# Selective-scan cross block with top-2 routed and shared expert feed-forward

A Trainium2 kernel in raw Bass, and a series of changes to it. Each change is traced through the code, then its result is given.

PE runs the convolution, the projections and the state sums. ScalarE evaluates the activations and the decays, GpSimd forms the scan inputs, and VectorE runs the scan, in two halves indexed by `th`. The gated result is turned into `yT_ps`, added to `x_sb`, normalised into `xh`, turned again into `xhT` and sent through a sigmoid router that picks two experts for each token. PE, ScalarE and VectorE then run the shared expert and the routed experts, the latter on rows held in `ring`, and VectorE sums the weighted results into `o_sb`. Eight PSUM banks are reused under many names, and `xh`, `xhT` and `o_sb` are views of the `soft` buffers. Only counting semaphores order the engines.

## The inputs

The reference program's inputs, by name, type and shape:

~~~text
x: float32 [4, 256, 256]
ctx_1024: float32 [4, 256, 128]
L0_xattn_in_proj_w: float32 [256, 128]
L0_xattn_conv_w: float32 [256, 1, 4]
L0_xattn_conv_b: float32 [256]
L0_xattn_x_proj_w: float32 [40, 256]
L0_xattn_dt_proj_w: float32 [256, 8]
L0_xattn_dt_proj_b: float32 [256]
L0_xattn_A_log: float32 [256, 16]
L0_xattn_D: float32 [256]
L0_ffn_gate_w: float32 [256, 16]
L0_ffn_expert_bias: float32 [16]
L0_ffn_shared_gate_w: float32 [256, 128]
L0_ffn_shared_up_w: float32 [256, 128]
L0_ffn_shared_down_w: float32 [128, 256]
L0_ffn_experts_gate_up: float32 [16, 256, 256]
L0_ffn_experts_down: float32 [16, 128, 256]
~~~

## The kernel

This version passes the check below. Parts that the changes do not touch are left out, as marked.

~~~python
from contextlib import ExitStack
import concourse.bass as bass
from concourse import mybir
import numpy as np
ALU = mybir.AluOpType
ACT = mybir.ActivationFunctionType
F32 = mybir.dt.float32
BF16 = mybir.dt.bfloat16
U32 = mybir.dt.uint32
AX_X = mybir.AxisListType.X
P = 128
LN2 = 0.6931471805599453
ATANH = (2.0000000012778267, 0.6666639578183403, 0.4002308285536912, 0.27970779753899433, 0.2818452560443701)
C4 = ATANH[4]
FACTORS = [(-r.real, r.imag ** 2) for r in np.roots(ATANH[::-1]) if r.imag > 0]
def block_kernel(nc, x, ctxT_in, inwT_in, taps_in, small_in, gu_in, dn_in, out):
    B, L, H = x.shape
    DM = ctxT_in.shape[0]
    K = taps_in.shape[1]
    E = gu_in.shape[1] - 1
    F = dn_in.shape[0]
    DI, NS, R = 256, 16, 8
    HB = DI // P
    LB = L // P
    NT = B * LB
    BH = 2
    TH = B // BH
    C = BH * L
    NBC = 2 * NS
    NPROJ = 3 * NBC + R
    TOPK = 2
    NJ = E + (TOPK * NT * P - E) // P
    SMALL = small_in.shape[1]
    assert C == 512 and DM == P and F == P and HB == 2 and LB == 2 and H == HB * P and NBC == 32
    EPS = 1e-5
    RING = 12
    BEHIND = 9
    HEAD = (6, 2)
    PE_HEAD = 6
    POOL_HEAD = (8, 2)
    WARM = (14, 12, 16, 9, 4, 6, 4, 5, 2)
    with ExitStack() as stack:
        def sb(name, shape, dt=F32):
            return stack.enter_context(nc.sbuf_tensor(name, shape, dt))
        def sem(name):
            return stack.enter_context(nc.semaphore(name))
        bank = [stack.enter_context(nc.psum_tensor(f"bank{i}", [P, 512], F32)) for i in range(8)]
        ctxT = sb("ctxT", [P, B, K - 1 + L])
        inwT = sb("inwT", [P, HB, P])
        cw_rep = sb("cw_rep", [P, HB, K, P])
# ... lines 51 to 54 left out
        def view(at, *dims):
            n = int(np.prod(dims))
            v = small[:, at:at + n]
            return v if len(dims) == 1 else v.rearrange(f"p (a b) -> p a b", a=dims[0])
# ... lines 59 to 89 left out
        yz = du_sb
        xh = soft["abs"][:].rearrange("p a h c -> p (a h c)").rearrange("p (t d) -> p t d", t=NT)
        xhT = soft["relu"][:].rearrange("p a h c -> p (a h c)").rearrange("p (k t q) -> p k t q", k=HB, t=NT)
        o_sb = soft["t"][:].rearrange("p a h c -> p (a h c)").rearrange("p (t d) -> p t d", t=NT)
        picked = [soft["s"], soft["v"]]
        rows = scan_in[:].rearrange("p a c -> p (a c)")[:, 0:NJ * H].rearrange("p (j d) -> p j d", j=NJ)
        xh_dram = nc.dram_tensor("xh_dram", [NT * P, H], F32).ap()
        YROWS = (1 + TOPK) * NT * P
        y_dram = nc.dram_tensor("y_dram", [YROWS + NJ * P, H], F32).ap()
        scoreT = dl_sb[0:E, :, :].rearrange("e a c -> e (a c)")
        score = sb("score", [P, NT, E])
        biased = sb("biased", [P, NT, E])
        top = sb("top", [P, NT, 8])
        topi = sb("topi", [P, NT, 8], U32)
        topf = sb("topf", [P, TOPK, NT])
        chosen = sb("chosen", [P, TOPK, NT, E])
        both = sb("both", [P, NT, E], BF16)
        prod = sb("prod", [P, TOPK, NT, E])
        raw_w = sb("raw_w", [P, TOPK, NT])
# ... lines 109 to 219 left out
        picked_second = [sem(f"picked_second{i}") for i in range(B)]
        weights_ready = sem("weights_ready")
        second_weighted = sem("second_weighted")
        targets_ready = sem("targets_ready")
        first_added = sem("first_added")
        xh_T = sem("xh_T")
        xh_c = sem("xh_c")
        logits = sem("logits")
        scored = sem("scored")
        score_T = sem("score_T")
        score_ready = sem("score_ready")
        route = sem("route")
        gu_made = sem("gu_made")
        silu_done = sem("silu_done")
        hm_ready = sem("hm_ready")
        h_T = sem("h_T")
        hT_ready = sem("hT_ready")
        down_done = sem("down_done")
        o_base = sem("o_base")
        o_ready = sem("o_ready")
        conv_ps = [bank[4], bank[5], bank[6], bank[7]]
        proj_ps = [bank[0], bank[1]]
        dtp_ps = [bank[2], bank[3], bank[4], bank[5]]
        y_ps = [bank[0], bank[1]]
        b_ps, c_ps = bank[2], bank[3]
        decay_ps = [[bank[6], bank[7]], [bank[4], bank[5]]]
        yT_ps = [bank[6], bank[7], bank[2], bank[3]]
        xhT_ps = [[bank[4], bank[5]], [bank[6], bank[7]]]
        logit_ps = [bank[0], bank[1]]
        score_ps = [bank[2], bank[3]]
        NTH = NT // TH
        def picked_rows(k):
            return picked[k][:].rearrange("p a h c -> p (a h c)").rearrange("p (t d) -> p t d", t=NT)
        def fetch_choice(engine, k):
            engine.wait_ge(y_out, 16 * NJ)
            for b in range(B):
                at = (1 + k) * NT * P + b * L
                engine.dma_start(picked_rows(k)[:, b * LB:(b + 1) * LB, :],
                                 y_dram[at:at + L, :].rearrange("(t p) d -> p t d", p=P)).then_inc((picked_first, picked_second)[k][b], 16)
        def act_stage(th, i, h):
            return th * 6 * HB + (HB * i + h + 1 if i < 2 else 2 * HB + 4 * h + i - 1)
        def dve_stage(th, i, h):
            return th * 4 * HB + (h + 1 if i == 0 else HB + 3 * h + i)
        block = stack.enter_context(nc.Block())
        @block.sync
        def _(sp):
            sp.dma_start(ctxT[:], ctxT_in).then_inc(in_first, 16)
            sp.dma_start(cw_rep[:], taps_in.partition_broadcast(P)).then_inc(in_taps, 16)
            sp.dma_start(x_sb[:], x.rearrange("b (t p) d -> p b t d", p=P)).then_inc(in_x, 16)
            sp.dma_start(gu_sb[:], gu_in).then_inc(in_ffn, 16)
            sp.dma_start(dn_sb[:], dn_in).then_inc(in_ffn, 16)
            for th in range(TH):
                sp.wait_ge(xh_ready[th], NTH)
                sp.dma_start(xh_dram[th * NTH * P:(th + 1) * NTH * P, :].rearrange("(t p) d -> p t d", p=P),
                             xh[:, th * NTH:(th + 1) * NTH, :]).then_inc(xh_out, 16)
            fetch_choice(sp, 0)
            for b in range(B):
                sp.wait_ge(o_ready, b + 1)
                sp.dma_start(out[b].rearrange("(t p) d -> p t d", p=P), o_sb[:, b * LB:(b + 1) * LB, :]).then_inc(out_done, 16)
            sp.wait_ge(out_done, 16 * B)
        @block.gpsimd
        def _(pool):
            nc.gpsimd.memset(ident[:], 0.0).then_inc(ident_zeroed, 1)
            nc.gpsimd.memset(minus_half[:], -0.5).then_inc(consts, 1)
            for i, c in enumerate((float(np.log(C4)), FACTORS[0][0], FACTORS[1][0])):
# ... lines 285 to 288 left out
            nc.gpsimd.iota(expert_no[:], [[1, E]], base=0, channel_multiplier=0,
                           allow_small_or_imprecise_dtypes=True).then_inc(consts, 1)
            nc.gpsimd.iota(count_up[:], [[1, P]], base=0, channel_multiplier=0,
                           allow_small_or_imprecise_dtypes=True).then_inc(consts_e, 1)
            nc.gpsimd.iota(block_no[:], [[P, NT]], base=0, channel_multiplier=0,
                           allow_small_or_imprecise_dtypes=True).then_inc(consts_e, 1)
            nc.gpsimd.iota(row_no[:], [[0, 1]], base=0, channel_multiplier=1,
                           allow_small_or_imprecise_dtypes=True).then_inc(consts_e, 1)
            nc.gpsimd.iota(block_t[:], [[NT, TOPK], [1, NT]], base=NT, channel_multiplier=0,
                           allow_small_or_imprecise_dtypes=True).then_inc(consts_e, 1)
# ... lines 299 to 314 left out
            def step_input(th):
                for h in range(HB):
                    pool.wait_ge(soft_dve, dve_stage(th, 3, h))
                    nc.gpsimd.tensor_tensor(dtu_sb[:, th, h, :], dt_sb[:, th, h, :], u_sb[:, th, h, :],
                                            ALU.mult).then_inc(dtu_ready, 1)
            def drive(th, j, q):
                pool.wait_ge(brep_copied, j + 1)
                for h in range(HB):
                    if not (isinstance(j, int) and j < 2):
                        pool.wait_ge(scanned, HB * j - 2 * HB + h + 1)
                    nc.gpsimd.tensor_tensor(dbu[:, q, h, :], dtu_sb[:, th, h, :], brep[:, q, :],
                                            ALU.mult).then_inc(dbu_ready, 1)
# ... lines 327 to 362 left out
        def _(act):
# ... lines 364 to 366 left out
            def make_u(k):
                th, h = divmod(k, HB)
                act.wait_ge(conv_done, k + 1)
                nc.scalar.activation(u_sb[:, th, h, :], conv_ps[k][:], ACT.Silu,
                                     bias=cb_sb[:, h:h + 1]).then_inc(u_ready, 1)
            def make_z(b):
                for h in range(HB):
                    t = b * HB + h
                    nc.scalar.activation(zs_sb[:, b // BH, h, (b % BH) * L:(b % BH + 1) * L], x_sb[:, b, h, :],
                                         ACT.Silu, bias=nmr[:, t:t + 1], scale=rstd[:, t:t + 1]).then_inc(z_ready, 1)
# ... lines 377 to 388 left out
            def absolute(th):
                for h in range(HB):
                    act.wait_ge(dtp_done, HB * th + h + 1)
                    nc.scalar.activation(soft["abs"][:, th, h, :], dtp_ps[th * HB + h][:], ACT.Abs,
                                         bias=db_sb[:, h:h + 1]).then_inc(abs_ready, 1)
            def first_exps(th):
                for h in range(HB):
                    act.wait_ge(abs_ready, HB * th + h + 1)
                    nc.scalar.activation(soft["s"][:, th, h, :], soft["abs"][:, th, h, :], ACT.Exp,
                                         scale=-1.0).then_inc(soft_act, 1)
                for h in range(HB):
                    act.wait_ge(soft_act, act_stage(th, 0, h))
                    nc.scalar.activation(soft["t"][:, th, h, :], soft["s"][:, th, h, :], ACT.Ln,
                                         bias=1.0, scale=0.5).then_inc(soft_act, 1)
            def second_exps(th, h):
                w = {n: v[:, th, h, :] for n, v in soft.items()}
                act.wait_ge(soft_dve, dve_stage(th, 0, h))
                nc.scalar.activation(w["s"], w["v"], ACT.Exp, scale=-1.0, bias=soft_c[:, 0:1]).then_inc(soft_act, 1)
                act.wait_ge(soft_act, act_stage(th, 2, h))
                nc.scalar.activation(w["t"], w["s"], ACT.Square, scale=1.0 / C4).then_inc(soft_act, 1)
                act.wait_ge(soft_act, act_stage(th, 3, h))
                nc.scalar.activation(w["abs"], w["t"], ACT.Square, bias=soft_c[:, 1:2]).then_inc(soft_act, 1)
                nc.scalar.activation(w["v"], w["t"], ACT.Square, bias=soft_c[:, 2:3]).then_inc(soft_act, 1)
# ... lines 412 to 417 left out
            def decay(th, n, j, q):
                first = isinstance(j, int) and j < 2
                act.wait_ge(brep_made, j + 1)
                if not first:
                    act.wait_ge(dbu_ready, HB * j - HB)
                nc.scalar.copy(brep[:, q, :], b_ps[:]).then_inc(brep_copied, 1)
                if first:
                    act.wait_ge(decay_zeroed, HB * (q + 1))
# ... lines 426 to 446 left out
                        decay(th, m * 2 + q, m * 2 + (th * NS + q), q)
            nc.scalar.preload_act_table(ACT.Sigmoid)
            def move_xhT(th):
                for k in range(HB):
                    act.wait_ge(xh_T, HB * th + k + 1)
                    nc.scalar.copy(xhT[:, k, th * NTH:(th + 1) * NTH, :].rearrange("p t q -> p (t q)"),
                                   xhT_ps[th][k][:]).then_inc(xh_c, 1)
            def sigmoid(th):
                act.wait_ge(logits, th + 1)
                nc.scalar.activation(scoreT[:, th * C:(th + 1) * C], logit_ps[th][0:E, :], ACT.Sigmoid).then_inc(scored, 1)
            def move_score(th):
                act.wait_ge(score_T, th + 1)
                nc.scalar.copy(score[:, th * NTH:(th + 1) * NTH, :].rearrange("p t e -> p (t e)"),
                               score_ps[th][:, 0:NTH * E]).then_inc(score_ready, 1)
            act.wait_ge(nmr_ready, 2)
            for t in range(NTH):
                nc.scalar.activation(xh[:, t, :], x_sb[:, t // LB, t % LB, :], ACT.Identity, bias=nmr[:, t:t + 1],
                                     scale=rstd[:, t:t + 1]).then_inc(xh_ready[0], 1)
            move_xhT(0)
            sigmoid(0)
            move_score(0)
            move_xhT(1)
            sigmoid(1)
            move_score(1)
            nc.scalar.preload_act_table(ACT.Silu)
            def gate(t):
                act.wait_ge(gu_made, t + 1)
                if t >= 2:
                    act.wait_ge(hm_ready, t - 1)
                nc.scalar.activation(sg[:, t % 2, :], bank[4 + t % 2][:, 0:F], ACT.Silu).then_inc(silu_done, 1)
            def move_hT(t):
                act.wait_ge(h_T, t + 1)
                if t >= 2:
                    act.wait_ge(down_done, t - 1)
                nc.scalar.copy(hT[:, t % 2, :], bank[6 + t % 2][:, 0:P]).then_inc(hT_ready, 1)
            for t in range(NT):
                gate(t)
# ... lines 484 to 486 left out
            def expert_gate(j, q):
                act.wait_ge(egu_made, j + 1)
                if not (isinstance(j, int) and j < 2):
                    act.wait_ge(ehm_ready, j - 1)
                nc.scalar.activation(sg[:, q, :], bank[2 + q][:, 0:F], ACT.Silu).then_inc(esilu_done, 1)
            def expert_hT(j, q):
                act.wait_ge(eh_T, j + 1)
                if not (isinstance(j, int) and j < 2):
                    act.wait_ge(edown_done, j - 1)
                nc.scalar.copy(hT[:, q, :], bank[4 + q][:, 0:P]).then_inc(ehT_ready, 1)
            def expert_y(j, q):
                act.wait_ge(edown_done, j + 1)
                nc.scalar.copy(rows[:, bass.ds(j, 1), :].rearrange("p a d -> p (a d)"), bank[6 + q][:, 0:H]).then_inc(y_moved, 1)
            expert_gate(0, 0)
            expert_gate(1, 1)
# ... lines 502 to 515 left out
            for t in range(NT):
                act.wait_ge(picked_second[t // LB], 16)
                nc.scalar.activation(picked_rows(1)[:, t, :], picked_rows(1)[:, t, :], ACT.Copy,
                                     scale=weight[:, 1, t:t + 1]).then_inc(second_weighted, 1)
        @block.vector
        def _(dve):
            dve.wait_ge(in_first, 32)
            dve.wait_ge(in_taps, 16)
            for h in range(HB):
                nc.vector.tensor_tensor(wkT[:, h, :, :], inwT[:, h, :].unsqueeze(1).to_broadcast([P, K, P]),
                                        cw_rep[:, h, :, :], ALU.mult).then_inc(taps_ready, 1)
            bn_count = [0]
            def stats(ts):
                for t in ts:
                    nc.vector.bn_stats(st6[:, t, :], x_sb[:, t // LB, t % LB, :]).then_inc(bn, 1)
                for i, t in enumerate(ts):
                    dve.wait_ge(bn, bn_count[0] + i + 1)
                    nc.vector.bn_aggr(mv[:, t, :], st6[:, t, :]).then_inc(bn, 1)
                bn_count[0] += 2 * len(ts)
                dve.wait_ge(bn, bn_count[0])
                nc.vector.tensor_scalar(ve[:, ts[0]:ts[-1] + 1], mv[:, ts[0]:ts[-1] + 1, 1], EPS, None,
                                        ALU.add).then_inc(var_ready, 1)
            dve.wait_ge(in_x, 16)
            stats(range(NT))
            dve.wait_ge(ident_ready, 1)
            idn = [ident[0:3 * NBC, q * NBC:(q + 1) * NBC] for q in range(3)]
            nc.vector.tensor_tensor(rowsel1[:], idn[0], idn[1], ALU.add).then_inc(rowsel1_ready, 1)
            dve.wait_ge(rowsel1_ready, 1)
            nc.vector.tensor_tensor(rowsel1[:], rowsel1[:], idn[2], ALU.add).then_inc(rowsel1_ready, 1)
            dve.wait_ge(rstd_ready, 1)
            nc.vector.scalar_tensor_tensor(out=nmr[:], in0=mv[:, :, 0], scalar=-1.0, in1=rstd[:],
                                           op0=ALU.mult, op1=ALU.mult).then_inc(nmr_ready, 1)
            dve.wait_ge(rowsel1_ready, 2)
            nc.vector.tensor_copy(rowsel[:], rowsel1[:].unsqueeze(2).to_broadcast([3 * NBC, NBC, P])).then_inc(rowsel_ready, 1)
            def copy_dl(th):
                dve.wait_ge(proj_done, th + 1)
                nc.vector.tensor_copy(dl_sb[3 * NBC:NPROJ, th, :], proj_ps[th][3 * NBC:NPROJ, :]).then_inc(dl_copied, 1)
            def split_bc(th):
                X = proj_ps[th][0:3 * NBC, :]
# ... lines 555 to 565 left out
            def relu(th):
                for h in range(HB):
                    dve.wait_ge(abs_ready, HB * th + h + 1)
                    nc.vector.tensor_scalar(soft["relu"][:, th, h, :], dtp_ps[th * HB + h][:], db_sb[:, h:h + 1], 0.0,
                                            ALU.add, ALU.max).then_inc(relu_ready, 1)
            def exponents(th):
                for h in range(HB):
                    dve.wait_ge(soft_act, act_stage(th, 1, h))
                    nc.vector.scalar_tensor_tensor(out=soft["v"][:, th, h, :], in0=soft["abs"][:, th, h, :], scalar=LN2,
                                                   in1=soft["t"][:, th, h, :], op0=ALU.add, op1=ALU.add).then_inc(soft_dve, 1)
            def step_size(th, h):
                w = {n: v[:, th, h, :] for n, v in soft.items()}
                dve.wait_ge(soft_act, act_stage(th, 5, h))
                for i, (n, m, (_, d)) in enumerate((("v", "s", FACTORS[1]), ("abs", "v", FACTORS[0]))):
                    nc.vector.scalar_tensor_tensor(out=w["v"], in0=w[n], scalar=d, in1=w[m],
                                                   op0=ALU.add, op1=ALU.mult).then_inc(soft_dve, 1)
                    dve.wait_ge(soft_dve, dve_stage(th, i + 1, h))
                dve.wait_ge(relu_ready, HB * th + h + 1)
                nc.vector.tensor_tensor(dt_sb[:, th, h, :], w["v"], w["relu"], ALU.add).then_inc(soft_dve, 1)
            def zero_decays(q):
                for h in range(HB):
                    nc.vector.memset(decay_ps[q][h][:].rearrange("p (b l) -> p b l", b=BH)[:, :, 0:1],
                                     0.0).then_inc(decay_zeroed, 1)
# ... lines 589 to 594 left out
            dve.wait_ge(a_exp, 1)
            nc.vector.tensor_scalar(A_sb[:], A_sb[:], -1.0, None, ALU.mult).then_inc(a_ready, 1)
            exponents(0)
            split_bc(1)
            step_size(0, 0)
            step_size(0, 1)
            relu(1)
            dve.wait_ge(relu_ready, HB * TH)
            zero_decays(1)
            def scan(j, q):
                first = isinstance(j, int) and j < 2
                for h in range(HB):
# ... lines 607 to 610 left out
                    nc.vector.tensor_tensor_scan(hst[:, h, :], decay_ps[q][h][:], dbu[:, q, h, :], 0.0,
                                                 ALU.mult, ALU.add).then_inc(scanned, 1)
                dve.wait_ge(crep_made, j + 1)
                for h in range(HB):
                    dve.wait_ge(scanned, HB * j + h + 1)
                    if not first:
                        dve.wait_ge(summed, HB * j - 2 * HB + h + 1)
                    nc.vector.tensor_tensor(hc[:, q, h, :], hst[:, h, :], c_ps[:], ALU.mult).then_inc(hc_ready, 1)
            def gate_y(th):
                dve.wait_ge(z_ready, NT)
                dve.wait_ge(summed, HB * NS * (th + 1))
                for h in range(HB):
                    nc.vector.tensor_tensor(yz[:, th, h, :], y_ps[h][:], zs_sb[:, th, h, :], ALU.mult).then_inc(yz_ready, 1)
            for th in range(TH):
                scan(th * NS, 0)
# ... lines 626 to 633 left out
                with dve.Fori(HEAD[th] // 2, NS // 2) as m:
                    for q in range(2):
                        scan(m * 2 + (th * NS + q), q)
            def residual(b):
                dve.wait_ge(yz_T, b + 1)
                xv = x_sb[:, b, :, :]
                nc.vector.tensor_tensor(xv, yT_ps[b][:].rearrange("p (t d) -> p t d", t=LB), xv, ALU.add).then_inc(x1_ready, 1)
            def norm(ts):
                for t in ts:
                    dve.wait_ge(rstd_ready, t // NTH + 2)
                    nc.vector.tensor_scalar(xh[:, t, :], x_sb[:, t // LB, t % LB, :], mv[:, t, 0:1], rstd[:, t:t + 1],
                                            ALU.subtract, ALU.mult).then_inc(xh_ready[1], 1)
            for b in range(BH):
                residual(b)
            dve.wait_ge(x1_ready, BH)
            stats(range(NTH))
            gate_y(TH - 1)
            dve.wait_ge(rstd_ready, 2)
            nc.vector.scalar_tensor_tensor(out=nmr[:, 0:NTH], in0=mv[:, 0:NTH, 0], scalar=-1.0, in1=rstd[:, 0:NTH],
                                           op0=ALU.mult, op1=ALU.mult).then_inc(nmr_ready, 1)
            for b in range(BH, B):
                residual(b)
            dve.wait_ge(x1_ready, B)
            stats(range(NTH, NT))
            norm(range(NTH, NT))
            step = [0]
            def link(ins):
                step[0] += 1
                ins.then_inc(route, 1)
                dve.wait_ge(route, step[0])
            def shared(t):
                dve.wait_ge(silu_done, t + 1)
                if t >= 2:
                    dve.wait_ge(h_T, t - 1)
                nc.vector.tensor_tensor(hm[:, t % 2, :], bank[4 + t % 2][:, F:2 * F], sg[:, t % 2, :],
                                        ALU.mult).then_inc(hm_ready, 1)
            for th in range(TH):
                ts = slice(th * NTH, (th + 1) * NTH)
                dve.wait_ge(score_ready, th + 1)
                link(nc.vector.tensor_tensor(biased[:, ts], score[:, ts], bias_sb.unsqueeze(1).to_broadcast([P, NTH, E]), ALU.add))
                for t in range(ts.start, ts.stop):
                    nc.vector.max(top[:, t, :], biased[:, t, :]).then_inc(route, 1)
                step[0] += NTH
                for t in range(ts.start, ts.stop):
                    dve.wait_ge(route, step[0] - ts.stop + t + 1)
                    nc.vector.max_index(topi[:, t, :], top[:, t, :], biased[:, t, :]).then_inc(route, 1)
                step[0] += NTH
                dve.wait_ge(route, step[0])
                link(nc.vector.tensor_copy(topf[:, :, ts], topi[:, ts, 0:TOPK].rearrange("p t k -> p k t")))
                for k in range(TOPK):
                    nc.vector.tensor_tensor(chosen[:, k, ts], expert_no[:].unsqueeze(1).to_broadcast([P, NTH, E]),
                                            topf[:, k, ts].unsqueeze(2).to_broadcast([P, NTH, E]), ALU.is_equal).then_inc(route, 1)
                step[0] += TOPK
                dve.wait_ge(route, step[0])
                nc.vector.tensor_tensor(both[:, ts], chosen[:, 0, ts], chosen[:, 1, ts], ALU.add).then_inc(both_ready, 1)
            flat = chosen[:].rearrange("p k t e -> p k (t e)")
            pflat = prod[:].rearrange("p k t e -> p k (t e)")
            dve.wait_ge(counted, 1)
            cnt = bank[3][:, NT * E:NT * E + E]
            link(nc.vector.tensor_tensor(full[:], cnt.unsqueeze(2).to_broadcast([P, E, NT]),
                                         block_no[:].unsqueeze(1).to_broadcast([P, E, NT]), ALU.is_gt))
            link(nc.vector.tensor_reduce(blocks_e[:], full[:], AX_X, ALU.add))
            shared(0)
            link(nc.vector.tensor_tensor_scan(upto[:], blocks_e[:], zeros_e[:], 0.0, ALU.add, ALU.add))
            link(nc.vector.tensor_tensor(base[:], upto[:], blocks_e[:], ALU.subtract))
            link(nc.vector.scalar_tensor_tensor(out=slot_e[:], in0=base[:].unsqueeze(1).to_broadcast([P, NT, E]),
                                                scalar=float(P), in1=bank[3][:, 0:NT * E].rearrange("p (t e) -> p t e", t=NT),
                                                op0=ALU.mult, op1=ALU.add))
            link(nc.vector.tensor_tensor(pflat, flat, slot_e[:].rearrange("p t e -> p (t e)").unsqueeze(1)
                                         .to_broadcast([P, TOPK, NT * E]), ALU.mult))
            link(nc.vector.tensor_reduce(slot_f[:], prod[:], AX_X, ALU.add))
            link(nc.vector.tensor_copy(slot_u[:], slot_f[:]))
            shared(1)
            link(nc.vector.tensor_scalar(slot_hi[:], slot_u[:], 7, None, ALU.logical_shift_right))
            link(nc.vector.tensor_scalar(slot_lo[:], slot_u[:], P - 1, None, ALU.bitwise_and))
            link(nc.vector.tensor_copy(hi_f[:], slot_hi[:]))
# ... lines 710 to 716 left out
            for k in range(TOPK):
                nc.vector.tensor_tensor(place[:, k], count_up[:].unsqueeze(1).to_broadcast([P, NT, P]),
                                        lo_f[:, k, :].unsqueeze(2).to_broadcast([P, NT, P]), ALU.is_equal).then_inc(base_ready, 1)
                if k == 0:
                    shared(3)
# ... lines 722 to 726 left out
            link(nc.vector.scalar_tensor_tensor(out=inv_f[:], in0=bank[3][:, 256 + 32:256 + 64], scalar=float(P), in1=inv_lo[:],
                                                op0=ALU.mult, op1=ALU.add))
            link(nc.vector.tensor_copy(inv_u[:], inv_f[:]))
            nc.vector.tensor_scalar(from_u[:], inv_u[:], NT * P - 1, None, ALU.bitwise_and).then_inc(tokens_ready, 1)
            link(nc.vector.tensor_reduce(expert_f[:], past, AX_X, ALU.add))
            link(nc.vector.tensor_scalar(expert_g[:], expert_f[:], float(E - 1), 1.0, ALU.min, ALU.add))
            nc.vector.tensor_copy(expert_u[:], expert_g[:]).then_inc(experts_ready, 1)
            shared(5)
            def open_o(i):
                dve.wait_ge(down_done, 2 * i + 2)
                nc.vector.tensor_tensor(o_sb.rearrange("p t d -> p (t d)")[:, i * 512:(i + 1) * 512], bank[i][:],
                                        x_sb[:].rearrange("p b t d -> p (b t d)")[:, i * 512:(i + 1) * 512],
                                        ALU.add).then_inc(o_base, 1)
            open_o(0)
            shared(6)
            open_o(1)
            shared(7)
            open_o(2)
            open_o(3)
# ... lines 746 to 749 left out
            def move_rows(j, q):
                dve.wait_ge(rows_T, j + 1)
                if not (isinstance(j, int) and j < 2):
                    dve.wait_ge(egu_made, j - 1)
                nc.vector.tensor_copy(rowsT[:, q, :, :], bank[q][:, 0:H].rearrange("p (k s) -> p k s", k=HB)).then_inc(rowsT_ready, 1)
            def expert_gated(j, q):
                dve.wait_ge(esilu_done, j + 1)
                if not (isinstance(j, int) and j < 2):
                    dve.wait_ge(eh_T, j - 1)
                nc.vector.tensor_tensor(hm[:, q, :], bank[2 + q][:, F:2 * F], sg[:, q, :], ALU.mult).then_inc(ehm_ready, 1)
            move_rows(0, 0)
            for j in range(2):
# ... lines 762 to 774 left out
            nc.vector.tensor_tensor(weight[:], raw_w[:], winv[:].unsqueeze(1).to_broadcast([P, TOPK, NT]),
                                    ALU.mult).then_inc(weights_ready, 1)
            dve.wait_ge(weights_ready, 1)
            dve.wait_ge(o_base, 4)
            for t in range(NT):
                dve.wait_ge(picked_first[t // LB], 16)
                nc.vector.scalar_tensor_tensor(out=o_sb[:, t, :], in0=picked_rows(0)[:, t, :], scalar=weight[:, 0, t:t + 1],
                                               in1=o_sb[:, t, :], op0=ALU.mult, op1=ALU.add).then_inc(first_added, 1)
                if t % LB == LB - 1:
                    ts = slice(t + 1 - LB, t + 1)
# ... lines 785 to 789 left out
        def _(pe):
            def conv(k):
                th, h = divmod(k, HB)
                pe.wait_ge(taps_ready, h + 1)
                for i in range(K):
                    last = nc.tensor.matmul(conv_ps[k][:], wkT[:, h, i, :], ctxT[:, th * BH:(th + 1) * BH, i:i + L],
                                            start=(i == 0), stop=(i == K - 1))
                last.then_inc(conv_done, 1)
            def proj(th):
                pe.wait_ge(u_ready, (th + 1) * HB)
                for h in range(HB):
                    last = nc.tensor.matmul(proj_ps[th][0:NPROJ, :], projT[:, h, :], u_sb[:, th, h, :],
                                            start=(h == 0), stop=(h == HB - 1))
                last.then_inc(proj_done, 1)
            def steps(th):
                pe.wait_ge(dl_copied, th + 1)
                for h in range(HB):
                    nc.tensor.matmul(dtp_ps[th * HB + h][:], dpT[:, h, :], dl_sb[3 * NBC:NPROJ, th, :],
                                     start=True, stop=True).then_inc(dtp_done, 1)
            pe.wait_ge(ident_ready, 1)
            def keep_warm(at, n):
                for _ in range(n):
                    nc.tensor.matmul(at[:, 0:P], ident[:], ident[:], start=True, stop=True)
# ... lines 813 to 823 left out
            def spread_b(th, n, j):
                if not (isinstance(j, int) and j == 0):
                    pe.wait_ge(brep_copied, j)
                nc.tensor.matmul(b_ps[:], sel(n), bc3[:, th, :], start=True, stop=True).then_inc(brep_made, 1)
            def spread_c(th, n, j):
                if not (isinstance(j, int) and j == 0):
                    pe.wait_ge(hc_ready, HB * j)
                nc.tensor.matmul(c_ps[:], sel(n + NS), bc3[:, th, :], start=True, stop=True).then_inc(crep_made, 1)
            def sel(m):
                return rowsel[:, m, :] if isinstance(m, int) else \
                    rowsel[:].rearrange("r n q -> r (n q)")[:, bass.ds(m * P, P)]
            def add_state(j, q, opens=False):
                for h in range(HB):
                    nc.tensor.matmul(y_ps[h][:], ident[:], hc[:, q, h, :], start=opens, stop=False,
                                     skip_group_check=True).then_inc(summed, 1)
            def add_du(th, h):
                pe.wait_ge(du_ready, HB * th + h + 1)
                nc.tensor.matmul(y_ps[h][:], ident[:], du_sb[:, th, h, :], start=False, stop=False, skip_group_check=True)
# ... lines 842 to 847 left out
            for th in range(TH):
# ... lines 849 to 855 left out
                for n in range(1, PE_HEAD):
                    spread_b(th, n + 1, j0 + n + 1)
                    spread_c(th, n, j0 + n)
                    if n == 1 and th >= 1:
                        pe.wait_ge(yz_ready, HB * th)
                    elif n == 1:
                        pe.wait_ge(split, 5 * TH)
                    add_state(j0 + n - 1, (n - 1) % 2, opens=(n == 1))
                    if n in (3, 5):
# ... lines 865 to 877 left out
                add_state(j0 + NS - 2, 0)
            def turn_y(b):
                th, i = divmod(b, BH)
                for t in range(LB):
                    for h in range(HB):
                        last = nc.tensor.transpose(yT_ps[b][:, t * H + h * P:t * H + (h + 1) * P],
                                                   yz[:, th, h, i * L + t * P:i * L + (t + 1) * P], ident[:])
                last.then_inc(yz_T, 1)
            for b in range(BH):
                turn_y(b)
            pe.wait_ge(hc_ready, TH * NS * HB)
            add_state(TH * NS - 1, 1)
            keep_warm(xhT_ps[0][1], WARM[3])
            pe.wait_ge(brep_copied, TH * NS)
            pe.wait_ge(yz_ready, HB * TH)
            for b in range(BH, B):
                turn_y(b)
            def turn_xh(th):
                for t in range(th * NTH, (th + 1) * NTH):
                    pe.wait_ge(xh_ready[th], t % NTH + 1)
                    for k in range(HB):
                        last = nc.tensor.transpose(xhT_ps[th][k][:, (t % NTH) * P:(t % NTH + 1) * P],
                                                   xh[:, t, k * P:(k + 1) * P], ident[:])
                        if t % NTH == NTH - 1:
                            last.then_inc(xh_T, 1)
            def router(th):
                pe.wait_ge(xh_c, HB * (th + 1))
                for k in range(HB):
                    last = nc.tensor.matmul(logit_ps[th][0:E, :], gatew_sb[:, k, :], xhT[:, k, th * NTH:(th + 1) * NTH, :],
                                            start=(k == 0), stop=(k == HB - 1))
                last.then_inc(logits, 1)
            def turn_score(th):
                pe.wait_ge(scored, th + 1)
                pe.wait_ge(x1_ready, BH + th + 1)
                for t in range(NTH):
                    col = (th * NTH + t) * P
                    last = nc.tensor.transpose(score_ps[th][:, t * E:(t + 1) * E], scoreT[:, col:col + P], ident[0:E, 0:E])
                last.then_inc(score_T, 1)
            turn_xh(0)
            keep_warm(logit_ps[0], WARM[4])
            router(0)
            turn_score(0)
            keep_warm(logit_ps[1], WARM[5])
            turn_xh(1)
            router(1)
            pe.wait_ge(in_ffn, 32)
            def gate_up(t):
                if t >= 2:
                    pe.wait_ge(hm_ready, t - 1)
                for k in range(HB):
                    last = nc.tensor.matmul(bank[4 + t % 2][:, 0:2 * F], xhT[:, k, t, :], gu_sb[:, 0, k, :],
                                            start=(k == 0), stop=(k == HB - 1))
                last.then_inc(gu_made, 1)
            def turn(t):
                pe.wait_ge(hm_ready, t + 1)
                if t >= 2:
                    pe.wait_ge(hT_ready, t - 1)
                nc.tensor.transpose(bank[6 + t % 2][:, 0:P], hm[:, t % 2, :], ident[:]).then_inc(h_T, 1)
            def down(t):
                pe.wait_ge(hT_ready, t + 1)
                nc.tensor.matmul(bank[t // 2][:, (t % 2) * H:(t % 2 + 1) * H], hT[:, t % 2, :], dn_sb[:, 0, :],
                                 start=True, stop=True).then_inc(down_done, 1)
            def count():
                pe.wait_ge(both_ready, TH)
                pe.wait_ge(consts_e, 8)
                bf = both[:].rearrange("p t e -> p (t e)")
                at = bank[3]
                nc.tensor.matmul(at[:, 0:NT * E], before[:], bf, start=True, stop=False, skip_group_check=True)
                for t in range(NT):
                    rest = NT - 1 - t
                    if rest:
                        nc.tensor.matmul(at[:, (t + 1) * E:NT * E], ones[:], both[:, t:t + 1, :].to_broadcast([P, rest, E]),
                                         start=False, stop=False, skip_group_check=True)
                    last = nc.tensor.matmul(at[:, NT * E:NT * E + E], ones[:], both[:, t, :],
                                            start=False, stop=(t == NT - 1), skip_group_check=True)
                last.then_inc(counted, 1)
            def invert():
                pe.wait_ge(token_of_ready, 2)
                for i in range(TOPK * NT):
                    k, t = divmod(i, NT)
                    if t == 0:
                        pe.wait_ge(base_ready, k + 1)
                    last = nc.tensor.matmul(bank[3][:, 256:256 + 64], place[:, k, t, :],
                                            token_of[:, k, t, :, :].rearrange("p c j -> p (c j)"),
                                            start=(i == 0), stop=(i == TOPK * NT - 1))
                last.then_inc(inverted, 1)
            gate_up(0)
            turn_score(1)
            gate_up(1)
            keep_warm(bank[6], WARM[6])
            count()
            keep_warm(bank[0], WARM[7])
            turn(0)
            gate_up(2)
            turn(1)
            down(0)
            gate_up(3)
# ... lines 975 to 995 left out
            def shift_experts(j):
                nc.tensor.reg_mov(before_last, last_one)
                nc.tensor.reg_mov(last_one, current)
                nc.tensor.reg_mov(current, upcoming)
            def load_upcoming(j):
                nc.tensor.reg_load(upcoming, expert_u[0:1, bass.ds(j, 1)])
            def turn_rows(j, q, g, n):
                if isinstance(j, int) and j < 2:
                    pe.wait_ge(o_base, j + 1)
                pe.wait_ge(gathered[g], n)
                if not (isinstance(j, int) and j < 2):
                    pe.wait_ge(rowsT_ready, j - 1)
                for k in range(HB):
                    last = nc.tensor.transpose(bank[q][:, k * P:(k + 1) * P],
                                               ring[:, g, k * P:(k + 1) * P], ident[:])
                last.then_inc(rows_T, 1)
            def expert_gate_up(j, q):
                e = nc.tensor.snap(current, min_val=1, max_val=E)
# ... lines 1014 to 1023 left out
            def expert_turn(j, q):
                pe.wait_ge(ehm_ready, j + 1)
                if not (isinstance(j, int) and j < 2):
                    pe.wait_ge(ehT_ready, j - 1)
                nc.tensor.transpose(bank[4 + q][:, 0:P], hm[:, q, :], ident[:]).then_inc(eh_T, 1)
            def expert_down(j, q):
                e = nc.tensor.snap(before_last, min_val=1, max_val=E)
                pe.wait_ge(ehT_ready, j + 1)
                if not (isinstance(j, int) and j < 2):
                    pe.wait_ge(y_moved, j - 1)
                nc.tensor.matmul(bank[6 + q][:, 0:H], hT[:, q, :],
                                 dn_sb[:].rearrange("p e f -> p (e f)")[:, bass.ds(e * H, H)],
                                 start=True, stop=True).then_inc(edown_done, 1)
# ... lines 1037 to 1059 left out
def lay_out(i):
    P = 128
    def blocks(a):
        return np.ascontiguousarray(a.reshape(2, P, -1).transpose(1, 0, 2))
    ctx, w_in, conv_w = i["ctx_1024"], i["L0_xattn_in_proj_w"], i["L0_xattn_conv_w"]
    B, L, DM = ctx.shape
    DI, _, K = conv_w.shape
# ... lines 1067 to 1071 left out
    R = dp.shape[1]
# ... lines 1073 to 1080 left out
    F = i["L0_ffn_shared_gate_w"].shape[1]
# ... lines 1082 to 1087 left out
def kernel(**inputs):
# ... lines 1089 to 1092 left out
    for name, a in lay_out({k: np.asarray(v) for k, v in inputs.items()}).items():
        a = np.ascontiguousarray(a)
        arrays[f"in_{name}_dram"] = a
        args.append(nc.dram_tensor(f"in_{name}_dram", a.shape, mybir.dt.from_np(a.dtype), kind="ExternalInput").ap())
    args.append(nc.dram_tensor("out_0_dram", inputs["x"].shape, F32, kind="ExternalOutput").ap())
# ... lines 1098 to 1101 left out
~~~

## The check

Each version is built for the chip and then run in the instruction-level simulator with its race detector on. The run must end, and the outputs must be finite and agree with the reference within bounds. A version can fail by a data race (a PSUM bank conflict among them), a semaphore race, a deadlock, NaN or inf, wrong values, a read of memory that it has not written, or a refusal by the build. The simulator fills memory that was never written with NaN and refuses most reads of bytes that still belong to an earlier tile.

## Change 1, to the kernel above

This one passes the check and is taken as given; a later change starts from it.

~~~diff
--- before.py
+++ after.py
@@ -34,7 +34,7 @@
     assert C == 512 and DM == P and F == P and HB == 2 and LB == 2 and H == HB * P and NBC == 32
     EPS = 1e-5
     RING = 12
-    BEHIND = 9
+    BEHIND = 10
     HEAD = (6, 2)
     PE_HEAD = 6
     POOL_HEAD = (8, 2)
@@ -96,7 +96,6 @@
         xh_dram = nc.dram_tensor("xh_dram", [NT * P, H], F32).ap()
         YROWS = (1 + TOPK) * NT * P
         y_dram = nc.dram_tensor("y_dram", [YROWS + NJ * P, H], F32).ap()
-        scoreT = dl_sb[0:E, :, :].rearrange("e a c -> e (a c)")
         score = sb("score", [P, NT, E])
         biased = sb("biased", [P, NT, E])
         top = sb("top", [P, NT, 8])
@@ -226,8 +225,6 @@
         xh_c = sem("xh_c")
         logits = sem("logits")
         scored = sem("scored")
-        score_T = sem("score_T")
-        score_ready = sem("score_ready")
         route = sem("route")
         gu_made = sem("gu_made")
         silu_done = sem("silu_done")
@@ -246,7 +243,6 @@
         yT_ps = [bank[6], bank[7], bank[2], bank[3]]
         xhT_ps = [[bank[4], bank[5]], [bank[6], bank[7]]]
         logit_ps = [bank[0], bank[1]]
-        score_ps = [bank[2], bank[3]]
         NTH = NT // TH
         def picked_rows(k):
             return picked[k][:].rearrange("p a h c -> p (a h c)").rearrange("p (t d) -> p t d", t=NT)
@@ -453,21 +449,16 @@
                                    xhT_ps[th][k][:]).then_inc(xh_c, 1)
             def sigmoid(th):
                 act.wait_ge(logits, th + 1)
-                nc.scalar.activation(scoreT[:, th * C:(th + 1) * C], logit_ps[th][0:E, :], ACT.Sigmoid).then_inc(scored, 1)
-            def move_score(th):
-                act.wait_ge(score_T, th + 1)
-                nc.scalar.copy(score[:, th * NTH:(th + 1) * NTH, :].rearrange("p t e -> p (t e)"),
-                               score_ps[th][:, 0:NTH * E]).then_inc(score_ready, 1)
+                nc.scalar.activation(score[:, th * NTH:(th + 1) * NTH, :].rearrange("p t e -> p (t e)"),
+                                     logit_ps[th][:, 0:NTH * E], ACT.Sigmoid).then_inc(scored, 1)
             act.wait_ge(nmr_ready, 2)
             for t in range(NTH):
                 nc.scalar.activation(xh[:, t, :], x_sb[:, t // LB, t % LB, :], ACT.Identity, bias=nmr[:, t:t + 1],
                                      scale=rstd[:, t:t + 1]).then_inc(xh_ready[0], 1)
             move_xhT(0)
             sigmoid(0)
-            move_score(0)
             move_xhT(1)
             sigmoid(1)
-            move_score(1)
             nc.scalar.preload_act_table(ACT.Silu)
             def gate(t):
                 act.wait_ge(gu_made, t + 1)
@@ -669,7 +660,7 @@
                                         ALU.mult).then_inc(hm_ready, 1)
             for th in range(TH):
                 ts = slice(th * NTH, (th + 1) * NTH)
-                dve.wait_ge(score_ready, th + 1)
+                dve.wait_ge(scored, th + 1)
                 link(nc.vector.tensor_tensor(biased[:, ts], score[:, ts], bias_sb.unsqueeze(1).to_broadcast([P, NTH, E]), ALU.add))
                 for t in range(ts.start, ts.stop):
                     nc.vector.max(top[:, t, :], biased[:, t, :]).then_inc(route, 1)
@@ -902,21 +893,14 @@
                             last.then_inc(xh_T, 1)
             def router(th):
                 pe.wait_ge(xh_c, HB * (th + 1))
-                for k in range(HB):
-                    last = nc.tensor.matmul(logit_ps[th][0:E, :], gatew_sb[:, k, :], xhT[:, k, th * NTH:(th + 1) * NTH, :],
-                                            start=(k == 0), stop=(k == HB - 1))
+                for t in range(NTH):
+                    for k in range(HB):
+                        last = nc.tensor.matmul(logit_ps[th][:, t * E:(t + 1) * E], xhT[:, k, th * NTH + t, :], gatew_sb[:, k, :],
+                                                start=(k == 0), stop=(k == HB - 1))
                 last.then_inc(logits, 1)
-            def turn_score(th):
-                pe.wait_ge(scored, th + 1)
-                pe.wait_ge(x1_ready, BH + th + 1)
-                for t in range(NTH):
-                    col = (th * NTH + t) * P
-                    last = nc.tensor.transpose(score_ps[th][:, t * E:(t + 1) * E], scoreT[:, col:col + P], ident[0:E, 0:E])
-                last.then_inc(score_T, 1)
             turn_xh(0)
             keep_warm(logit_ps[0], WARM[4])
             router(0)
-            turn_score(0)
             keep_warm(logit_ps[1], WARM[5])
             turn_xh(1)
             router(1)
@@ -962,7 +946,6 @@
                                             start=(i == 0), stop=(i == TOPK * NT - 1))
                 last.then_inc(inverted, 1)
             gate_up(0)
-            turn_score(1)
             gate_up(1)
             keep_warm(bank[6], WARM[6])
             count()
~~~

## Change 2, on top of change 1

~~~diff
--- before.py
+++ after.py
@@ -38,7 +38,7 @@
     HEAD = (6, 2)
     PE_HEAD = 6
     POOL_HEAD = (8, 2)
-    WARM = (14, 12, 16, 9, 4, 6, 4, 5, 2)
+    WARM = (14, 12, 16, 0, 4, 6, 4, 5, 2)
     with ExitStack() as stack:
         def sb(name, shape, dt=F32):
             return stack.enter_context(nc.sbuf_tensor(name, shape, dt))
@@ -460,6 +460,9 @@
             move_xhT(1)
             sigmoid(1)
             nc.scalar.preload_act_table(ACT.Silu)
+            act.wait_ge(xh_ready[1], NTH)
+            for b in range(BH, B):
+                nc.scalar.copy(x_sb[:, b, :, :], yT_ps[b][:].rearrange("p (t d) -> p t d", t=LB)).then_inc(x1_ready, 1)
             def gate(t):
                 act.wait_ge(gu_made, t + 1)
                 if t >= 2:
@@ -516,9 +519,13 @@
                 nc.vector.tensor_tensor(wkT[:, h, :, :], inwT[:, h, :].unsqueeze(1).to_broadcast([P, K, P]),
                                         cw_rep[:, h, :, :], ALU.mult).then_inc(taps_ready, 1)
             bn_count = [0]
-            def stats(ts):
+            def x_rows(t):
+                return x_sb[:, t // LB, t % LB, :]
+            def summed_rows(t):
+                return yT_ps[t // LB][:, (t % LB) * H:(t % LB + 1) * H]
+            def stats(ts, of=x_rows):
                 for t in ts:
-                    nc.vector.bn_stats(st6[:, t, :], x_sb[:, t // LB, t % LB, :]).then_inc(bn, 1)
+                    nc.vector.bn_stats(st6[:, t, :], of(t)).then_inc(bn, 1)
                 for i, t in enumerate(ts):
                     dve.wait_ge(bn, bn_count[0] + i + 1)
                     nc.vector.bn_aggr(mv[:, t, :], st6[:, t, :]).then_inc(bn, 1)
@@ -632,20 +639,19 @@
             def norm(ts):
                 for t in ts:
                     dve.wait_ge(rstd_ready, t // NTH + 2)
-                    nc.vector.tensor_scalar(xh[:, t, :], x_sb[:, t // LB, t % LB, :], mv[:, t, 0:1], rstd[:, t:t + 1],
+                    nc.vector.tensor_scalar(xh[:, t, :], summed_rows(t), mv[:, t, 0:1], rstd[:, t:t + 1],
                                             ALU.subtract, ALU.mult).then_inc(xh_ready[1], 1)
             for b in range(BH):
                 residual(b)
             dve.wait_ge(x1_ready, BH)
+            gate_y(TH - 1)
             stats(range(NTH))
-            gate_y(TH - 1)
             dve.wait_ge(rstd_ready, 2)
             nc.vector.scalar_tensor_tensor(out=nmr[:, 0:NTH], in0=mv[:, 0:NTH, 0], scalar=-1.0, in1=rstd[:, 0:NTH],
                                            op0=ALU.mult, op1=ALU.mult).then_inc(nmr_ready, 1)
             for b in range(BH, B):
-                residual(b)
-            dve.wait_ge(x1_ready, B)
-            stats(range(NTH, NT))
+                dve.wait_ge(yz_T, b + 1)
+            stats(range(NTH, NT), summed_rows)
             norm(range(NTH, NT))
             step = [0]
             def link(ins):
@@ -724,6 +730,7 @@
             nc.vector.tensor_copy(expert_u[:], expert_g[:]).then_inc(experts_ready, 1)
             shared(5)
             def open_o(i):
+                dve.wait_ge(x1_ready, B)
                 dve.wait_ge(down_done, 2 * i + 2)
                 nc.vector.tensor_tensor(o_sb.rearrange("p t d -> p (t d)")[:, i * 512:(i + 1) * 512], bank[i][:],
                                         x_sb[:].rearrange("p b t d -> p (b t d)")[:, i * 512:(i + 1) * 512],
@@ -880,9 +887,17 @@
             add_state(TH * NS - 1, 1)
             keep_warm(xhT_ps[0][1], WARM[3])
             pe.wait_ge(brep_copied, TH * NS)
-            pe.wait_ge(yz_ready, HB * TH)
             for b in range(BH, B):
-                turn_y(b)
+                nc.tensor.matmul(yT_ps[b][:], ident[:], x_sb[:, b, :, :], start=True, stop=False, skip_group_check=True)
+            for h in range(HB):
+                pe.wait_ge(yz_ready, HB * (TH - 1) + h + 1)
+                for b in range(BH, B):
+                    for t in range(LB):
+                        col = (b - BH) * L + t * P
+                        last = nc.tensor.matmul(yT_ps[b][:, t * H + h * P:t * H + (h + 1) * P], yz[:, TH - 1, h, col:col + P],
+                                                ident[:], start=False, stop=(h == HB - 1), skip_group_check=True)
+                    if h == HB - 1:
+                        last.then_inc(yz_T, 1)
             def turn_xh(th):
                 for t in range(th * NTH, (th + 1) * NTH):
                     pe.wait_ge(xh_ready[th], t % NTH + 1)
@@ -923,6 +938,7 @@
                                  start=True, stop=True).then_inc(down_done, 1)
             def count():
                 pe.wait_ge(both_ready, TH)
+                pe.wait_ge(x1_ready, B)
                 pe.wait_ge(consts_e, 8)
                 bf = both[:].rearrange("p t e -> p (t e)")
                 at = bank[3]
~~~

For the second half, the residual is summed in `yT_ps` by matmuls, `stats` and `norm` read it there, and ScalarE copies it to `x_sb`. Two things are to be checked: whether every `yz` matmul adds to the `x_sb` values its `yT_ps[b]` bank holds, and whether `x1_ready` and `xh_ready[1]` order the copies against all other accesses to those banks and `x_sb`.

Each opening matmul, `ident` times `x_sb[:, b, :, :]` with `start=True`, writes all 512 columns of `bank[2]` or `bank[3]`. It follows the waits for `hc_ready` at 64 and `brep_copied` at 32, so the readers of `c_ps` and `b_ps` are finished. For one `b`, two `h` and two `t` give four disjoint 128-column slices, all with `start=False`, and no other start touches these banks in between. The Trainium skill's PSUM page states that such a matmul adds where the written-bit is set, and the opening matmul set it everywhere. Every `yz` product lands on `x_sb` values.

VectorE waits for `yz_T` at 3 and 4 before `stats` and `norm` read the banks. Four `norm` writes bring `xh_ready[1]` to 4, and ScalarE waits for that, so PE's reads of `x_sb` and VectorE's reads of the banks precede the copies. `residual` brings `x1_ready` to 2 and the copies to 4. `open_o` waits for `B` before reading `x_sb`, and `count()` before writing `bank[3]`. The copies need `router(1)`, which PE issues ahead of `count()`, so no circle forms.

Verdict: it passes the check.

Result: the version passed the check.

## Change 3, on top of change 2

~~~diff
--- before.py
+++ after.py
@@ -38,7 +38,7 @@
     HEAD = (6, 2)
     PE_HEAD = 6
     POOL_HEAD = (8, 2)
-    WARM = (14, 12, 16, 0, 4, 6, 4, 5, 2)
+    WARM = (14, 12, 16, 9, 4, 6, 4, 5, 2)
     with ExitStack() as stack:
         def sb(name, shape, dt=F32):
             return stack.enter_context(nc.sbuf_tensor(name, shape, dt))
@@ -459,10 +459,10 @@
             sigmoid(0)
             move_xhT(1)
             sigmoid(1)
-            nc.scalar.preload_act_table(ACT.Silu)
             act.wait_ge(xh_ready[1], NTH)
             for b in range(BH, B):
                 nc.scalar.copy(x_sb[:, b, :, :], yT_ps[b][:].rearrange("p (t d) -> p t d", t=LB)).then_inc(x1_ready, 1)
+            nc.scalar.preload_act_table(ACT.Silu)
             def gate(t):
                 act.wait_ge(gu_made, t + 1)
                 if t >= 2:
@@ -938,7 +938,6 @@
                                  start=True, stop=True).then_inc(down_done, 1)
             def count():
                 pe.wait_ge(both_ready, TH)
-                pe.wait_ge(x1_ready, B)
                 pe.wait_ge(consts_e, 8)
                 bf = both[:].rearrange("p t e -> p (t e)")
                 at = bank[3]
~~~

The Silu table preload moves after the copies into `x_sb`, `WARM[3]` returns to 9, and `count()` no longer waits on `x1_ready`. Two things are to be checked: whether `keep_warm(xhT_ps[0][1], WARM[3])` writes its bank only after `scan` has finished reading it, and whether the copy out of `yT_ps[3]` is ordered before the matmuls of `count()` into `bank[3]`.

`xhT_ps[0][1]` is `bank[5]`, which `scan` reads as `decay_ps[1][1]`. Each `hc` product waits for `scanned` at `HB * j + h + 1`; the last one needs 64 and brings `hc_ready` to 64. PE passes `pe.wait_ge(hc_ready, TH * NS * HB)` before `keep_warm`, so the nine matmuls follow the last read. This place holds.

`yT_ps[3]` is `bank[3]`. On ScalarE, `sigmoid(1)` brings `scored` to 2, and only then come the two copies, which bring `x1_ready` to 3 and 4. VectorE's second routing pass waits for `scored` at 2 and raises `both_ready` to 2; the only `x1_ready` wait it has passed is for `BH`, which is 2. `count()` waits for `both_ready` at 2 and `consts_e` at 8, and neither carries news of the copies. PE is therefore ordered after `sigmoid(1)` and no later ScalarE work.

The first matmul of `count()`, into `at[:, 0:NT * E]`, can write `bank[3]` while the copy of `b` = 3 reads it. The Trainium skill's PSUM page calls two engines in one bank and quadrant a collision that can corrupt the read.

Verdict: it fails with a data race.

Result: the version failed with a data race.

~~~text
PsumBankConflict: PSUM bank conflict (core 0): PE WRITE(bank3) and the earlier Activation READ(bank3) both use PSUM bank 3, partitions 0-31, and nothing orders them: the earlier instruction is Activation instruction #151 and engine PE is only synchronized with Activation instructions through #149. Two engines may not access one 2048-byte PSUM bank within the same 32-partition quadrant at the same time, reads included and whether or not their bytes overlap (here partitions 0-127 on Activation and 0-127 on PE): the bank is one single-ported RAM per partition and the hardware does not arbitrate. On trn2 the NEFF runs to completion and NRT reports TRAINIUM_NC_ERROR_TYPE_PSUM_COLLISION (NRT_EXEC_COMPLETED_WITH_ERR, code 1004), a colliding read can return corrupted data and a colliding Activation or DVE write is mostly dropped; measured for every pairing of a PE write, an Activation read or write and a DVE read or write in one block, clean across quadrants and across banks. Order the two with a semaphore wait, or put them on different banks. (neuron-cc's scheduler fences such pairs, in a pass concourse does not run; Tile serializes the accesses to each PSUM bank.)
[cut]
~~~

## Change 4, to the kernel above

~~~diff
--- before.py
+++ after.py
@@ -655,7 +655,7 @@
                 residual(b)
             dve.wait_ge(x1_ready, B)
             stats(range(NTH, NT))
-            norm(range(NTH, NT))
+            norm(range(NTH // 2, NT))
             step = [0]
             def link(ins):
                 step[0] += 1
@@ -686,18 +686,22 @@
                 step[0] += TOPK
                 dve.wait_ge(route, step[0])
                 nc.vector.tensor_tensor(both[:, ts], chosen[:, 0, ts], chosen[:, 1, ts], ALU.add).then_inc(both_ready, 1)
+            shared(0)
             flat = chosen[:].rearrange("p k t e -> p k (t e)")
             pflat = prod[:].rearrange("p k t e -> p k (t e)")
+            link(nc.vector.tensor_tensor(pflat, flat, score[:].rearrange("p t e -> p (t e)").unsqueeze(1)
+                                         .to_broadcast([P, TOPK, NT * E]), ALU.mult))
+            link(nc.vector.tensor_reduce(raw_w[:], prod[:], AX_X, ALU.add))
+            shared(1)
             dve.wait_ge(counted, 1)
-            cnt = bank[3][:, NT * E:NT * E + E]
+            cnt = bank[7][:, NT * E:NT * E + E]
             link(nc.vector.tensor_tensor(full[:], cnt.unsqueeze(2).to_broadcast([P, E, NT]),
                                          block_no[:].unsqueeze(1).to_broadcast([P, E, NT]), ALU.is_gt))
             link(nc.vector.tensor_reduce(blocks_e[:], full[:], AX_X, ALU.add))
-            shared(0)
             link(nc.vector.tensor_tensor_scan(upto[:], blocks_e[:], zeros_e[:], 0.0, ALU.add, ALU.add))
             link(nc.vector.tensor_tensor(base[:], upto[:], blocks_e[:], ALU.subtract))
             link(nc.vector.scalar_tensor_tensor(out=slot_e[:], in0=base[:].unsqueeze(1).to_broadcast([P, NT, E]),
-                                                scalar=float(P), in1=bank[3][:, 0:NT * E].rearrange("p (t e) -> p t e", t=NT),
+                                                scalar=float(P), in1=bank[7][:, 0:NT * E].rearrange("p (t e) -> p t e", t=NT),
                                                 op0=ALU.mult, op1=ALU.add))
             link(nc.vector.tensor_tensor(pflat, flat, slot_e[:].rearrange("p t e -> p (t e)").unsqueeze(1)
                                          .to_broadcast([P, TOPK, NT * E]), ALU.mult))
~~~

`norm` starts at `NTH // 2`, `raw_w` is computed before the wait on `counted`, `shared(0)` moves, a second call of `shared(1)` is added, and the counts are read from `bank[7]`. Two things are to be checked: whether each `xh` row has one ordered writer and `xh_ready[1]` counts match their waiters, and whether `bank[7]` holds the results of `count()` when `cnt` and `slot_e` use them.

`xh` is a view of `soft["abs"]`. ScalarE writes rows 0 to 3 after `nmr_ready` reaches 2 and raises `xh_ready[0]`; PE's `turn_xh(0)` transposes row 2 once that count is 3. With `NTH // 2` = 2, `norm` on VectorE also writes rows 2 and 3. For row 2 it waits for `rstd_ready` at 2, which VectorE had already passed before making `nmr`. Its latest wait on PE work is `yz_T` at 4, inside `residual(3)`. PE issues `turn_xh(0)` after the matching `turn_y(3)`, so nothing orders the transposes of row 2 before VectorE's write of row 2. That write races with PE's read.

The same place miscounts: six increments reach `xh_ready[1]`, while `turn_xh(1)` expects 1 to 4 for rows 4 to 7.

`count()` still has `at = bank[3]`, whereas `cnt` and `slot_e` now read `bank[7]`, which `turn_xh(1)` filled as `xhT_ps[1][1]`. That is a second fault, but those reads stand behind the routing loop and the wait for `counted`, later in VectorE's queue than `norm`.

Verdict: it fails with a data race.

Result: the version failed with a data race.

~~~text
RaceCondition: Single-core race (core 0)
WRITE(soft_abs) without proper synchronization with prior op READ(soft_abs) which is PE instruction #228, but this WRITE is only synchronized with PE instructions through #223.
Prior Instruction I-1862 :  PE Matmult wait:S[xh_ready0]>=3 out=[dt.float32@bank4_set+256:[[512, 128], [1, 128]]] in=[dt.float32@ident_set:[[128, 128], [1, 128]], dt.float32@soft_abs_set+512:[[2048, 128], [1, 128]]] start_tensor_calc=True stop_tensor_calc=True is_transpose=True tile_size=(128, 128) tile_position=(0, 0) 
[cut]
~~~

## Change 5, on top of change 2

~~~diff
--- before.py
+++ after.py
@@ -38,7 +38,7 @@
     HEAD = (6, 2)
     PE_HEAD = 6
     POOL_HEAD = (8, 2)
-    WARM = (14, 12, 16, 0, 4, 6, 4, 5, 2)
+    WARM = (14, 12, 16, 9, 4, 6, 4, 5, 2)
     with ExitStack() as stack:
         def sb(name, shape, dt=F32):
             return stack.enter_context(nc.sbuf_tensor(name, shape, dt))
@@ -459,10 +459,10 @@
             sigmoid(0)
             move_xhT(1)
             sigmoid(1)
-            nc.scalar.preload_act_table(ACT.Silu)
             act.wait_ge(xh_ready[1], NTH)
             for b in range(BH, B):
                 nc.scalar.copy(x_sb[:, b, :, :], yT_ps[b][:].rearrange("p (t d) -> p t d", t=LB)).then_inc(x1_ready, 1)
+            nc.scalar.preload_act_table(ACT.Silu)
             def gate(t):
                 act.wait_ge(gu_made, t + 1)
                 if t >= 2:
~~~

The Silu table preload moves after the two copies from `yT_ps` into `x_sb`, and `WARM[3]` returns to 9. Two things are to be checked: whether `keep_warm(xhT_ps[0][1], WARM[3])` writes its bank only after the last `scan` reader and before `turn_xh` fills it, and whether `x1_ready` reaches `B` without needing work that PE issues after `count()`.

`xhT_ps[0][1]` is `bank[5]`, read by `scan` as `decay_ps[1][1]`. The `hc` product for `j` = 31, `h` = 1 waits for `scanned` at 64 and brings `hc_ready` to 64. PE waits for `TH * NS * HB` = 64 before `keep_warm`, so all nine matmuls come after the last scan read. `turn_xh(0)` stands later in PE's queue, where matmuls complete in program order, and its four 128-column transposes for `k` = 1 replace the whole bank.

`residual(0)` and `residual(1)` bring `x1_ready` to 2, and the two ScalarE copies bring it to `B` = 4. Ahead of the copies, ScalarE waits for `xh_T` at 4, `logits` at 2 and `xh_ready[1]` at 4. The first two come from `turn_xh(1)` and `router(1)`, which PE issues before `count()`. The third comes from `norm`, behind `yz_T` at 4, whose matmuls PE issues earlier still. The preload follows the copies and precedes `gate(0)`, the first Silu after it. `count()` therefore waits for nothing that lies behind it on PE, and its write to `bank[3]` follows both copies.

Verdict: it passes the check.

Result: the version passed the check.
